# A change to a kernel

A Trainium2 kernel in raw Bass. Each change is traced through the code before it is run; then its result is given, and at the end why.

## The inputs

From the reference program:

~~~python
kernel_name = 'mk_gnn_resnorm_d2_gnn_r16_1a518b'
~~~

The reference program's inputs, by name, type and shape:

~~~text
x: float32 [6250, 128]
src: int32 [106250]
dst: int32 [106250]
edge_attr_32: float32 [106250, 32]
edge_type_2: int32 [106250]
edge_type_8: int32 [106250]
edge_weight: float32 [106250]
L0_gnn_Wq: float32 [128, 128]
L0_gnn_Wk: float32 [128, 128]
L0_gnn_Wv: float32 [128, 128]
L0_gnn_rel_q: float32 [2, 128]
L0_gnn_rel_k: float32 [2, 128]
L0_gnn_rel_v: float32 [2, 128]
L0_gnn_Wt: float32 [32, 128]
L0_gnn_bt: float32 [128]
L0_gnn_Wd1: float32 [2, 64]
L0_gnn_bd1: float32 [64]
L0_gnn_Wd2: float32 [64, 8]
L0_gnn_bd2: float32 [8]
L0_gnn_decay_scale: float32 [8]
L0_gnn_c_mag: float32 []
L0_gnn_hyp_beta: float32 [8]
L0_gnn_logit_alpha: float32 [8]
L0_gnn_Wo: float32 [128, 128]
L0_gnn_bo: float32 [128]
L0_gnn_g1: float32 [128]
L0_gnn_be1: float32 [128]
L0_gnn_g2: float32 [128]
L0_gnn_be2: float32 [128]
L0_gnn_Wf1: float32 [128, 512]
L0_gnn_bf1: float32 [512]
L0_gnn_Wf2: float32 [512, 128]
L0_gnn_bf2: float32 [128]
L1_gnn_task_embedding: float32 [128]
L1_gnn_W_src: float32 [128, 128]
L1_gnn_b_src: float32 [128]
L1_gnn_W_dst: float32 [128, 128]
L1_gnn_b_dst: float32 [128]
L1_gnn_edge_emb: float32 [8, 128]
L1_gnn_att: float32 [4, 32]
L1_gnn_W_out: float32 [128, 128]
L1_gnn_b_out: float32 [128]
L1_gnn_norm_w: float32 [128]
L1_gnn_norm_b: float32 [128]
L1_gnn_W_film: float32 [128, 256]
L1_gnn_b_film: float32 [256]
~~~

## The kernel

This version passes the check below. Parts that the changes do not touch are left out, as marked.

~~~python
import math
from contextlib import ExitStack
import numpy as np
import concourse.bass as bass
from concourse import mybir
F32 = mybir.dt.float32
BF16 = mybir.dt.bfloat16
I32 = mybir.dt.int32
ALU = mybir.AluOpType
ACT = mybir.ActivationFunctionType
AX = mybir.AxisListType
ET = mybir.EngineType
P = 128
D = 128
# ... lines 15 to 17 left out
QS = 4
GROUPS = 4
BIG = 1e30
H0, H1 = 8, 4
# ... lines 22 to 24 left out
R_FIRST, R_LAST = 120, 121
LQ = 8
RQ = 16
JB = 3
W0, W1 = D + H0, D + H1
R0 = 3 * D + H0
LQ0, RQ0, LAG0, NQN = 4, 12, 7, 2
# ... lines 32 to 35 left out
    def __init__(self, sem, per, credit=0):
        self.sem, self.per, self.credit = sem, per, credit
# ... lines 38 to 40 left out
    def __init__(self, eng, sem, base=0):
        self.eng, self.sem, self.base, self.n = eng, sem, base, 0
# ... lines 43 to 52 left out
def bc(ap, axis, n):
    a = ap.unsqueeze(axis)
    shape = list(a.shape)
    shape[axis] = n
    return a.broadcast_to(shape)
# ... lines 58 to 85 left out
class Kept:
    def __init__(self, nc, ctx, io, sz):
        self.io, self.sz = io, sz
        S, nbp = sz.steps, sz.nbp
        def sb(name, shape, dt=F32):
            return ctx.enter_context(nc.sbuf_tensor(name, shape, dt))
        self.tile_block = sb("tile_block", [2, S], I32)
        self.iden = sb("iden", [P, P])
        self.iota = sb("iota_f", [P, P])
        self.part = sb("part", [P, 1])
# ... lines 96 to 153 left out
def stage(nc, ctx, prefix, retired=None):
    def sb(name, shape, dt=F32):
        return ctx.enter_context(nc.sbuf_tensor(f"{prefix}_{name}", shape, dt))
    def pb(name, shape, dt=F32):
        return ctx.enter_context(nc.psum_tensor(f"{prefix}_{name}", shape, dt))
    def sem(name):
        s = ctx.enter_context(nc.semaphore(f"{prefix}_{name}"))
        if retired is not None:
            retired.append(s.num)
        return s
# ... lines 164 to 179 left out
def prepare(nc, k, ctx):
    io, sz = k.io, k.sz
    T, S, NB = sz.tiles, sz.steps, sz.nb
    C = S // P if S % P == 0 else S // P + 1
    sb, pb, sem = stage(nc, ctx, "pre", k.retired)
# ... lines 185 to 216 left out
    loaded, ident, vec, vdone, pool, sched, late, act_s = (sem(n) for n in (
# ... lines 218 to 276 left out
        V = nc.vector
# ... lines 278 to 336 left out
def edge_rows(nc, k, ctx, both_i, bno, scheduled, banks):
    io, sz = k.io, k.sz
    S = sz.steps
    C = S // P
    NX = sz.joins
    sb, pb, sem = stage(nc, ctx, "er", k.retired)
# ... lines 343 to 370 left out
    vec, edge_major, ent_out, rows_done, ends_in, sched2, out, sched2_out, turned, kept, numbered = (sem(m) for m in (
# ... lines 372 to 382 left out
        V = nc.vector
# ... lines 384 to 456 left out
    def on_tensor(pe):
# ... lines 458 to 494 left out
def tables0(nc, k, ctx):
# ... lines 496 to 502 left out
    sb, pb, sem = stage(nc, ctx, "tab", k.retired)
# ... lines 504 to 512 left out
    bias = sb("bias", [BN, 2, 2, D])
# ... lines 514 to 529 left out
    vec, toact, fract, prepared, spread_w = (sem(m) for m in ("vec", "toact", "fract", "prepared", "spread_w"))
# ... lines 531 to 596 left out
        V = nc.vector
# ... lines 598 to 609 left out
        V = nc.vector
# ... lines 611 to 637 left out
        V = nc.vector
# ... lines 639 to 653 left out
    def rows(dve, emptied):
        V = nc.vector
# ... lines 656 to 668 left out
        A = nc.scalar
# ... lines 670 to 731 left out
    def on_tensor(pe, edges, edge_major):
# ... lines 733 to 768 left out
    return dict(early=early, weights=weights, sync=on_sync, first_gpsimd=first_gpsimd, gpsimd=on_gpsimd, first_vector=first_vector, norms=norms, scales=scales,
                rows=rows, scalar=on_scalar, tensor=on_tensor, banks=[*pq, *pkv])
# ... lines 771 to 814 left out
def nth0(i, c, per=1, plus=0):
    v = c * per + plus
    return v if i is None else i * (RQ0 * per) + v
def edges0(nc, k):
    io, sz = k.io, k.sz
    NBP, S, T = sz.nbp, sz.steps, sz.tiles
    W = W0
    NQUAD = S // QS
    GS = LQ0 * QS
    BQ = 1
    with ExitStack() as ctx:
        sb, pb, sem = stage(nc, ctx, "e0", k.retired)
        qm, acc = k.qm, k.acc0
        rows = Carve(k.pair)([P, RQ0 * QS, R0])
        node = [sb(f"node{u}", [P, NQN * QS * P], BF16) for u in range(3)]
# ... lines 830 to 832 left out
        oht = [sb(f"oht{u}", [P, QS * P]) for u in range(3)]
        oh = [sb(f"oh{u}", [P, QS, R_LAST + 1]) for u in range(2)]
        bound = [sb(f"bound{u}", [P, BQ * QS, W]) for u in range(3)]
        lg = [sb(f"lg{u}", [P, H0, GS]) for u in range(3)]
        d2 = [sb(f"d2{u}", [P, GS]) for u in range(3)]
        dist = sb("dist", [P, GS])
        far = sb("far", [P, H0, GS])
# ... lines 840 to 842 left out
        below = sb("below", [P, P])
        ext = sb("ext", [P, P])
        wbd = sb("wbd", [P, QS, D])
        p_t = pb("p_t", [P, QS, D])
# ... lines 847 to 853 stand in the diff
        feat_in = [sem(f"feat_in{u}") for u in range(6)]
        rows_in = k.gathered0
        oht_built, times, points = sem("oht_built"), sem("times"), sem("points")
        keyed, multiplied, squared = sem("keyed"), sem("multiplied"), sem("squared")
# ... lines 858 to 864 stand in the diff
            v = c // LQ0 * per + plus
            return v if i is None else i * (RQ0 // LQ0 * per) + v
        def slot(i, c, ring, per):
            v = per * (c // ring + 1)
            return v if i is None else i * (RQ0 // ring * per) + v
        def whole(emit):
            for c in range(NQUAD + LAG0 + 4):
                emit(None, c)
        with nc.Block() as block:
            @block.sync
            def _(sp):
                tiles = {}
                def load_group(i, c):
                    u = c // LQ0 % 3
                    g = group(i, c)
                    if i is not None or c >= 3 * LQ0:
                        sp.wait_ge(maxed, group(i, c, 1, -2))
                    sp.dma_start(gate[u][:, :], k.d_gate[bass.ds(g * GS, GS), :].unsqueeze(0).broadcast_to([H0, GS, P + 1]))\
                        .then_inc(group_in[u], 16)
                    sp.dma_start(decay[u][:, :], k.d_decay[bass.ds(g * GS, GS), :].rearrange("t (h e) -> h t e", h=H0))\
                        .then_inc(group_in[u], 16)
                def load_node(i, c):
                    u = c // NQN % 3
                    if i is not None or c >= 3 * NQN:
                        sp.wait_ge(oht_built, nth0(i, c - 2 * NQN))
                    g = c // NQN if i is None else i * (RQ0 // NQN) + c // NQN
                    for d, a, b in ((k.d_node, 0, BN), (k.d_type2, BN, P)):
                        rows_of = d.rearrange("(g s) e -> g (s e)", s=NQN * QS)[bass.ds(g, 1), :]
                        sp.dma_start(node[u][a:b, :], rows_of.broadcast_to([b - a, NQN * QS * P])).then_inc(node_in[u], 16)
                def load_feat(i, c):
                    if c % 4 == 1 or c == 0:
                        tiles["of"] = load_steps(nc, k, ET.SP, 0, nth0(i, c, QS), 4 if c else 1)
                    if i is not None or c >= 6:
                        sp.wait_ge(times, nth0(i, c - 5))
# ... lines 899 to 914 left out
                for d, w in ((k.d_bound0, W0), (k.d_bound1, W1)):
                    for c0, c1 in ((0, P - 24), (P - 24, w)):
                        sp.dma_start(d[sz.quads * QS:S, :, c0:c1].rearrange("s k w -> (s k) w"),
                                     k.iden[0:2 * (S - sz.quads * QS), 24:24 + c1 - c0]).then_inc(zeroed, 16)
                for c in range(0, 4, NQN):
# ... lines 920 to 928 left out
            def _(pl):
                def gather(i, c):
                    if i is not None or c >= RQ0:
                        pl.wait_ge(sums, nth0(i, c - RQ0 + 1, 2))
                    apart(pl, k.passed)
                    for t in range(QS):
                        nc.gpsimd.indirect_dma_start(
                            rows[:, c % RQ0 * QS + t, 0:3 * D], None, k.d_table0,
                            bass.IndirectOffsetOnAxis(ap=k.index0[:, c * QS + t:c * QS + t + 1], axis=0))\
                            .then_inc(rows_in[c % RQ0], 16)
                for c in range(sz.quads):
                    gather(None, c)
            @block.vector
# ... lines 942 to 959 stand in the diff
                    r = c % RQ0 * QS
                    key = rows[:, r:r + QS, 0:D]
                    def add(t):
                        if not live(i, a):
                            return
                        if t == 0:
                            dve.wait_ge(evicted, nth0(i, a + 1, 2))
                        to = acc[:, bass.ds(count["blocks"][t], 1), :]
                        dve.wait_ge(vec, count["added"])
                        v.did(V.tensor_tensor(to, to, bound[a // BQ % 3][0:BN, a % BQ * QS + t, :].unsqueeze(1), ALU.add))
                        count["added"] = v.base + v.n
                    m = c - LQ0
                    leveling = c % LQ0 == 0 and live(i, m)
                    m1 = c - 1 - LQ0
                    maxing = c % LQ0 == 1 and live(i, m1)
                    if live(i, c):
                        dve.wait_ge(rows_in[c % RQ0], slot(i, c, RQ0, 16 * QS))
                        dve.wait_ge(times, nth0(i, c + 1))
                        V.tensor_tensor(key, key, p_t[:, :, :], ALU.add).then_inc(keyed, 1)
                    add(0)
                    if live(i, c):
                        dve.wait_ge(keyed, nth0(i, c + 1))
                        dve.wait_ge(points, nth0(i, c + 1))
                        V.tensor_tensor(key, key, p_x[c % 2][:, :, 0:D], ALU.mult).then_inc(multiplied, 1)
                    add(1)
                    if live(i, c):
                        dve.wait_ge(multiplied, nth0(i, c + 1))
# ... lines 987 to 999 stand in the diff
                    if leveling:
                        u = m // LQ0 % 3
                        dve.wait_ge(rooted, group(i, m, 1, 1))
# ... lines 1003 to 1017 stand in the diff
                        v.settle()
                        dve.sem_inc(leveled, 1)
                    if maxing:
                        v.settle()
                        v.did(V.tensor_tensor_scan(fwd[:, :], gate[u][:, 0:P], scaled_l[:, :], -3 * BIG, ALU.add, ALU.max))
                    add(3)
                    if maxing:
                        v.settle()
                        mine = top[m1 // LQ0 % 2]
                        if i is not None or m1 >= 2 * LQ0:
                            dve.wait_ge(kept, group(i, m1, 1, -1))
                        v(V.tensor_tensor_scan(mine[:, ::-1], gate[u][:, 1:P + 1][:, ::-1], fwd[:, ::-1], -3 * BIG,
                                               ALU.add, ALU.max))
                        if i is not None or m1 >= LQ0:
                            dve.wait_ge(exps, group(i, m1))
                        V.tensor_tensor(below[:, :], scaled_l[:, :], mine[:, :], ALU.subtract).then_inc(maxed, 1)
                    if live(i, a):
                        dve.wait_ge(vec, count["added"])
                        dve.sem_inc(added, 1)
# ... lines 1037 to 1044 stand in the diff
                    V.tensor_scalar(k.apart[:, j:j + 1], k.joinf[:, j:j + 1], k.entry[:, bass.ds(tiles[j % 16], 1)], None, ALU.subtract)
                whole(emit)
            @block.scalar
            def _(act):
                A = nc.scalar
                tiles = {}
                def load_feat(i, c):
                    if c % 4 == 1 or c == 0:
                        tiles["of"] = load_steps(nc, k, ET.Activation, 0, nth0(i, c, QS), 4 if c else 1)
                    if i is not None or c >= 6:
                        act.wait_ge(times, nth0(i, c - 5))
                    for t in range(2, QS):
                        j = (c - 1) % 4 * QS + t if c else t
# ... lines 1058 to 1069 stand in the diff
                            if h == 0 and w % BQ == 0 and (i is not None or w >= 3 * BQ):
                                act.wait_ge(added, nth0(i, w - 2 * BQ))
                                n = w // BQ // 3
                                act.wait_ge(bound_out[w // BQ % 3], 16 * n if i is None else i * (RQ0 // BQ // 3 * 16) + 16 * n)
                            t = w % BQ * QS + 2 * h
                            A.copy(bound[w // BQ % 3][0:R_LAST + 1, t:t + 2, :], p_r[h][0:R_LAST + 1, :, 0:W]).then_inc(evicted, 1)
                    if live(i, w):
# ... lines 1077 to 1088 stand in the diff
                        act.wait_ge(squared, nth0(i, c + 1) if live(i, c) else sz.quads)
                        if i is not None or c >= LQ0:
                            act.wait_ge(leveled, group(i, c))
                        A.activation(dist[:, :], d2[c // LQ0 % 3][:, :], ACT.Sqrt).then_inc(rooted, 1)
                    if c % LQ0 == 1 and live(i, c - 1 - LQ0):
                        g = c - 1 - LQ0
                        act.wait_ge(maxed, group(i, g, 1, 1))
                        if i is not None or g >= LQ0:
# ... lines 1097 to 1102 stand in the diff
            @block.tensor
            def _(pe):
                M = nc.tensor.matmul
                held = {}
                pe.wait_ge(weights_in, 16 * QS)
                def edge(i, c):
                    if c % 4 == 1 or c == 0:
                        held["blocks"] = load_steps(nc, k, ET.PE, 1, nth0(i, c, QS), 4 if c else 1)
                    of = [held["blocks"][(c - 1) % 4 * QS + t if c else t] for t in range(QS)]
                    r = c % RQ0 * QS
                    pe.wait_ge(feat_in[c % 6], slot(i, c, 6, 16 * QS))
                    if i is not None or c >= 1:
                        pe.wait_ge(keyed, nth0(i, c))
                    M(p_t[:, :, :].rearrange("p t d -> p (t d)"), feat[c % 6][:, :], wbd[:, :, :].rearrange("p t d -> p (t d)"),
                      start=True, stop=True).then_inc(times, 1)
                    pe.wait_ge(oht_built, nth0(i, c + 1))
                    pe.wait_ge(rows_in[c % RQ0], slot(i, c, RQ0, 16 * QS))
                    if i is not None or c >= 2:
                        pe.wait_ge(squared, nth0(i, c - 1))
                    x = p_x[c % 2]
                    for h in range(2):
                        M(x[:, 2 * h:2 * h + 2, D:2 * D], k.iden[:, :], rows[:, r + 2 * h:r + 2 * h + 2, D:2 * D], start=True, stop=True)
                        for t in range(2 * h, 2 * h + 2):
                            last = M(x[:, t, :], oht[c % 3][:, t * P:(t + 1) * P], qm[:, bass.ds(of[t], 1), :],
                                     start=False, stop=True, skip_group_check=True)
                    last.then_inc(points, 1)
                def emit(i, c):
# ... lines 1130 to 1135 stand in the diff
                            for t in range(2 * h, 2 * h + 2):
                                last = M(p_r[h][0:R_LAST + 1, t - 2 * h, 0:W], oh[w % 2][:, t, :],
                                         rows[:, w % RQ0 * QS + t, 2 * D:R0], start=True, stop=True)
# ... lines 1139 to 1155 stand in the diff
    def __init__(self, nc, k, ctx):
        self.io, self.k = k.io, k
        NBP = k.sz.nbp
        sb, pb, sem = stage(nc, ctx, "w0")
# ... lines 1160 to 1194 left out
def nodes0(nc, k, w):
# ... lines 1196 to 1200 left out
    with ExitStack() as ctx:
        sb, pb, sem = stage(nc, ctx, "n0", k.retired)
# ... lines 1203 to 1223 left out
        bias = sb("bias", [P, 3])
# ... lines 1225 to 1228 left out
        folded, bias_summed, biased, vec = sem("folded"), sem("bias_summed"), sem("biased"), sem("vec")
        normed, turned, lifted = sem("normed"), sem("turned"), sem("lifted")
# ... lines 1231 to 1249 left out
        with nc.Block() as block:
            @block.sync
            def _(sp):
# ... lines 1253 to 1256 left out
                sp.dma_start(xd[BN:P, :, :], bc(k.d_types1, 1, NBP)).then_inc(types_in, 16)
                for t, (b, n) in enumerate(groups):
                    u = t % 2
                    rows = slice(b * BN, (b + n) * BN)
                    sp.wait_ge(x1_made, done(t, "block"))
                    sp.dma_start(k.d_x1[rows, :].rearrange("(b p) d -> p b d", p=BN), x1[u][:, 0:n, :]).then_inc(x1_out[u], 16)
                    sp.wait_ge(rows_made, done(t, "block"))
                    sp.dma_start(k.d_table1[rows, :].rearrange("(b p) d -> p b d", p=BN), srow[u][:, 0:n, :]).then_inc(rows_out[u], 16)
# ... lines 1265 to 1270 left out
            def _(dve):
# ... lines 1272 to 1330 left out
                def scale(t, r, root, p_y, col, to, made):
# ... lines 1332 to 1370 left out
            def _(act):
                A = nc.scalar
                for it in range(NGR + 3):
# ... lines 1374 to 1398 left out
                    if at(it - 3):
# ... lines 1400 to 1404 left out
                        for j in range(n):
                            act.wait_ge(out_summed, b0 + j + 1)
                            A.activation(x1[t % 2][:, j, :], p_out(b0 + j)[0:BN, 2 * W1:2 * W1 + D], ACT.Copy,
                                         scale=r3[:, j:j + 1]).then_inc(x1_made, 1)
# ... lines 1409 to 1429 left out
            def _(pe):
                M = nc.tensor.matmul
                def turn(t):
# ... lines 1433 to 1440 left out
                    last.then_inc(turned, 1)
# ... lines 1442 to 1518 left out
def nth(i, c, per=1, plus=0):
    v = c * per + plus
    return v if i is None else i * (RQ * per) + v
def edges1(nc, k):
    io, sz = k.io, k.sz
    NBP, S = sz.nbp, sz.steps
    W = W1
    NQUAD = S // QS
    with ExitStack() as ctx:
        sb, pb, sem = stage(nc, ctx, "e1", k.retired)
# ... lines 1529 to 1531 left out
        rows = cut([P, RQ * QS, W])
        bound = [cut([P, 4 * QS, W]) for u in range(2)]
        node = [sb(f"node{u}", [P, LQ * QS * P], BF16) for u in range(2)]
        gate = [sb(f"gate{u}", [P, P + 1]) for u in range(2)]
        att = sb("att", [P, D])
        oht = [sb(f"oht{u}", [P, QS * P]) for u in range(4)]
        oh = [sb(f"oh{u}", [P, QS, R_LAST + 1]) for u in range(2)]
        prod = sb("prod", [P, QS, D])
        lg = [sb(f"lg{u}", [P, H1, LQ * QS]) for u in range(2)]
        fwd = sb("fwd", [P, P])
        top = [sb(f"top{u}", [P, P]) for u in range(2)]
        below = sb("below", [P, P])
        ext = sb("ext", [P, P])
# ... lines 1545 to 1552 stand in the diff
        gate_in = [sem(f"gate_in{u}") for u in range(2)]
        rows_in = k.gathered
        oht_built, x_summed, x_read, scaled = sem("oht_built"), sem("x_summed"), sem("x_read"), sem("scaled")
        signs, distanced = sem("signs"), sem("distanced")
        turned, maxed, exps, back, spread = sem("turned"), sem("maxed"), sem("exps"), sem("back"), sem("spread")
        sums, evicted, added = sem("sums"), sem("evicted"), sem("added")
        kept, bound_out = sem("kept"), [sem(f"bound_out{u}") for u in range(2)]
        vec = sem("vec")
# ... lines 1561 to 1564 left out
        def live(i, c):
            return i is not None or 0 <= c < sz.quads
        with nc.Block() as block:
            @block.sync
            def _(sp):
                sp.dma_start(att[:, :], io["L1_gnn_att"].rearrange("h d -> (h d)").partition_broadcast(P)).then_inc(att_in, 16)
                def group_in(i, c):
                    u = c // LQ % 2
                    g = c // LQ if i is None else i * 2 + c // LQ
                    if i is not None or c >= 2 * LQ:
                        sp.wait_ge(oht_built, nth(i, c - LQ))
                    sp.dma_start(node[u][0:BN, :], k.d_node.rearrange("(g s) e -> g (s e)", s=LQ * QS)[bass.ds(g, 1), :]
                                 .broadcast_to([BN, LQ * QS * P])).then_inc(node_in[u], 16)
                    sp.dma_start(node[u][BN:P, :], k.d_type8.rearrange("(g s) e -> g (s e)", s=LQ * QS)[bass.ds(g, 1), :]
                                 .broadcast_to([NT, LQ * QS * P])).then_inc(node_in[u], 16)
                    if i is not None or c >= 2 * LQ:
                        sp.wait_ge(maxed, nth(i, c // LQ - 1) if i is None else i * 2 + (c // LQ - 1))
                    sp.dma_start(gate[u][:, :], k.d_gate[bass.ds(g * (LQ * QS), LQ * QS), :].unsqueeze(0)
                                 .broadcast_to([H1, LQ * QS, P + 1])).then_inc(gate_in[u], 16)
# ... lines 1584 to 1592 left out
            def _(pl):
                def gather(i, c):
                    if i is not None or c >= RQ:
                        pl.wait_ge(sums, nth(i, c - RQ + 1, 2))
                    apart(pl, k.passed)
                    for t in range(QS):
                        r = c % RQ * QS + t
                        nc.gpsimd.indirect_dma_start(
                            rows[:, r, :], None, k.d_table1,
                            bass.IndirectOffsetOnAxis(ap=index1[:, c * QS + t:c * QS + t + 1], axis=0))\
                            .then_inc(rows_in[c % RQ], 16)
                for c in range(sz.quads):
                    gather(None, c)
            @block.vector
            def _(dve):
                V = nc.vector
# ... lines 1609 to 1614 stand in the diff
                counted = {}
                def emit(i, c):
                    w, a = c - LAG, c - LAG - 1
                    g_u = c // LQ % 2
                    v = Chain(dve, vec, counted["base"])
                    mine = lg[g_u][:, :, c % LQ * QS:c % LQ * QS + QS]
                    if live(i, c):
# ... lines 1622 to 1631 stand in the diff
                        v.did(V.tensor_reduce(mine.rearrange("p h t -> p t h"),
# ... lines 1633 to 1642 stand in the diff
                                        p_x[c % 2][:, :, D:W], ALU.add).then_inc(x_read, 1)
                    def add(t):
                        if not live(i, a):
                            return
                        if t == 0:
                            dve.wait_ge(evicted, nth(i, a + 1, 2))
                        to = acc[t % 2][:, bass.ds(counted["blocks"][(a - 1) % 4 * QS + t if a else t], 1), :]
                        v.settle(but=1)
# ... lines 1651 to 1662 stand in the diff
                    add(1)
                    if maxing:
                        v.settle()
                        if i is not None or n >= 1:
# ... lines 1667 to 1671 left out
                    if maxing:
                        if i is not None or m >= LQ:
                            dve.wait_ge(exps, m // LQ if i is None else i * 2 + m // LQ)
                        V.tensor_tensor(below[:, :], p_l[:, :], top[u][:, :], ALU.subtract).then_inc(maxed, 1)
# ... lines 1676 to 1683 left out
            def _(act):
                A = nc.scalar
                def distance(i, c):
                    u = c // LQ % 2
                    if c % LQ == 0:
                        act.wait_ge(node_in[u], 32 * (c // LQ // 2 + 1) if i is None else i * 32 + 32 * (c // LQ // 2 + 1))
                    if i is not None or c >= 4:
                        act.wait_ge(x_summed, nth(i, c - 3))
                    q = c % LQ * QS * P
                    A.activation(oht[c % 4][:, :], node[u][:, q:q + QS * P], ACT.Abs, bias=unpart[:, :]).then_inc(distanced, 1)
                def transposed_onehot(i, c):
                    act.wait_ge(distanced, nth(i, c + 1))
                    A.activation(oht[c % 4][:, :], oht[c % 4][:, :], ACT.Relu, bias=ones[:, :], scale=-1.0).then_inc(oht_built, 1)
                def emit(i, c):
# ... lines 1698 to 1708 stand in the diff
                            if h == 0 and w % 4 == 0 and (i is not None or w >= 8):
                                act.wait_ge(added, nth(i, w - 4))
                                n = w // 8
                                act.wait_ge(bound_out[w // 4 % 2], 16 * n if i is None else i * 32 + 16 * n)
                            t = w % 4 * QS + 2 * h
                            A.copy(bound[w // 4 % 2][0:R_LAST + 1, t:t + 2, :], p_r[h][0:R_LAST + 1, :, 0:W]).then_inc(evicted, 1)
                            if h == 0 and live(i, c + 3):
                                transposed_onehot(i, c + 3)
                        if w % 4 == 3 or not live(i, w + 1):
                            n = w % 4 + 1
                            act.wait_ge(evicted, nth(i, w + 1, 2))
                            act.dma_start(k.d_bound1[bass.ds(nth(i, w - n + 1, QS), n * QS), :, :].rearrange("s k w -> k s w"),
                                          bound[w // 4 % 2][R_FIRST:R_LAST + 1, 0:n * QS, :]).then_inc(bound_out[w // 4 % 2], 16)
                    if live(i, c + 3) and not live(i, w):
                        transposed_onehot(i, c + 3)
                    if c % LQ == 0 and live(i, m):
                        act.wait_ge(maxed, m // LQ + 1 if i is None else i * 2 + (m // LQ + 1))
                        if i is not None or m >= LQ:
                            act.wait_ge(back, m // LQ if i is None else i * 2 + m // LQ)
                        A.activation(ext[:, :], below[:, :], ACT.Exp).then_inc(exps, 1)
                        A.copy(k.tops[:, bass.ds(m // LQ if i is None else i * 2 + m // LQ, 1), :],
                               top[m // LQ % 2][:, 0:P:P - 1].unsqueeze(1)).then_inc(kept, 1)
                act.wait_ge(signs, 2)
                for c in range(3):
                    distance(None, c)
                    transposed_onehot(None, c)
                for u in range(2):
                    A.activation(k.acc1[u], k.part[0:BN, 0:1].unsqueeze(2).broadcast_to([BN, NBP, W]), ACT.Copy, scale=0.0)\
# ... lines 1737 to 1739 left out
            def _(pe):
                M = nc.tensor.matmul
                held = {}
                def edge(i, c):
                    if c % 4 == 1 or c == 0:
                        held["blocks"] = load_steps(nc, k, ET.PE, 1, nth(i, c, QS), 4 if c else 1)
                    pe.wait_ge(oht_built, nth(i, c + 1))
                    pe.wait_ge(rows_in[c % RQ], 16 * QS * (c // RQ + 1) if i is None else i * (16 * QS) + 16 * QS * (c // RQ + 1))
                    if i is not None or c >= 2:
                        pe.wait_ge(x_read, nth(i, c - 1))
                    r = c % RQ * QS
                    x = p_x[c % 2]
                    for h in range(2):
                        M(x[:, 2 * h:2 * h + 2, 0:W], k.iden[:, :], rows[:, r + 2 * h:r + 2 * h + 2, :], start=True, stop=False)
                        for t in range(2 * h, 2 * h + 2):
                            last = M(x[:, t, 0:W], oht[c % 4][:, t * P:(t + 1) * P],
                                     xd[:, bass.ds(held["blocks"][(c - 1) % 4 * QS + t if c else t], 1), :], start=False, stop=(t == 2 * h + 1))
# ... lines 1757 to 1776 stand in the diff
                            for t in range(2 * h, 2 * h + 2):
                                last = M(p_r[h][0:R_LAST + 1, t - 2 * h, 0:W], oh[w % 2][:, t, :],
                                         rows[:, w % RQ * QS + t, :], start=True, stop=True)
                            last.then_inc(sums, 1)
                edge(None, 0)
# ... lines 1782 to 1788 left out
def join_tiles(nc, k, H, W, LS, d_bound, acc, tag, bring=None, centre=None):
    sz = k.sz
    S, TE, NJ = sz.steps, sz.etiles, sz.joins
# ... lines 1792 to 1794 left out
    with ExitStack() as ctx:
        sb, pb, sem = stage(nc, ctx, f"jt{tag}", k.retired)
# ... lines 1797 to 1804 left out
        halves = [cut([P, NJ // 2, BN]), sb("oh", [P, NJ - NJ // 2, BN])]
# ... lines 1806 to 1809 left out
        ids_in, parts_in, vec, lined, below, exps, turned, shared, built, sums = (sem(m) for m in (
            "ids_in", "parts_in", "vec", "lined", "below", "exps", "turned", "shared", "built", "sums"))
        adds = {}
        def oh(j):
# ... lines 1814 to 1816 left out
        with nc.Block() as block:
# ... lines 1818 to 1830 left out
            def _(dve):
                V = nc.vector
                v = Chain(dve, vec)
                if centre is not None:
                    V.tensor_scalar(centre.cen[:, :], k.iden[:, :], -1.0 / D, None, ALU.add).then_inc(centre.cen_made, 1)
# ... lines 1836 to 1849 left out
                dve.wait_ge(turned, 1)
                val = parts[:, :, 0:D].rearrange("p t (h d) -> p t h d", h=H)
                share = p_w[:, 0:TE * H].rearrange("p (t h) -> p t h", h=H)
                v.did(V.tensor_tensor(val, val, bc(share, 3, D // H), ALU.mult))
                V.tensor_tensor(parts[:, :, D:D + H], parts[:, :, D:D + H], share, ALU.mult).then_inc(shared, 1)
# ... lines 1855 to 1867 left out
            def _(act):
                act.wait_ge(below, 1)
                nc.scalar.activation(ids[:, :], ids[:, :], ACT.Exp).then_inc(exps, 1)
                if centre is not None:
                    for n, (c, m) in enumerate(centre.chunks()):
                        act.wait_ge(centre.mixed, n + 1)
                        nc.scalar.copy(centre.xT[:, c:c + m], p_c[:, n % 4, 0:m]).then_inc(centre.centred, 1)
            @block.tensor
            def _(pe):
# ... lines 1877 to 1881 left out
                pe.wait_ge(exps, 1)
                for t in range(TE):
                    last = nc.tensor.transpose(p_w[:, t * H:(t + 1) * H], ids[:, t * P:(t + 1) * P], k.iden[0:H, 0:H])
                last.then_inc(turned, 1)
# ... lines 1886 to 1913 left out
class Weights1:
    def __init__(self, nc, k, ctx):
        self.io, self.k = k.io, k
        NBP = k.sz.nbp
        sb, pb, sem = stage(nc, ctx, "w1")
# ... lines 1919 to 1941 left out
def nodes1(nc, k, w):
    io, sz = k.io, k.sz
    NBP = sz.nbp
    W = D + H1
# ... lines 1946 to 1950 left out
    with ExitStack() as ctx:
        sb, pb, sem = stage(nc, ctx, "n1", k.retired)
# ... lines 1953 to 1970 left out
        tb, film_mm, toact, th, folded, vec = (sem(m) for m in ("tb", "film_mm", "toact", "th", "folded", "vec"))
        normed, turned, lifted, summed = sem("normed"), sem("turned"), sem("lifted"), sem("summed")
# ... lines 1973 to 2195 left out
~~~

## The check

Each version is built for the chip and then run in the instruction-level simulator with its race detector on. The run must end, and the outputs must be finite and agree with the reference within bounds. A version can fail by a data race, a semaphore race, a deadlock, NaN or inf, wrong values, a read of memory that it has not written, or a refusal by the build. The simulator fills memory that was never written with NaN and refuses most reads of bytes that still belong to an earlier tile. The race detector takes semaphore waits and drains, with what follows from them, as order. Queue order serves between TensorE's matmuls and transposes, except in the row-tile case below; on another engine it does not order a compute instruction's write after an earlier compute instruction's read, whatever the distance. It also counts as data races, when nothing orders them, two engines on one PSUM bank and 32-partition quadrant, reads included; two matmuls from different row tiles of one tiling mode into one bank and quadrant; and two Pool instructions in which different Q7 cores both read or both write the same 16 partitions, the cores being counted from each operand's start partition. A wait on an engine's compute instruction covers its earlier compute instructions. Most reads of SBUF or PSUM bytes last written under another tensor's name are refused, padding included.

## Change 1, to the kernel above

~~~diff
--- before.py
+++ after.py
@@ -847,7 +847,9 @@
         p_x = [pb(f"p_x{u}", [P, QS, 2 * D]) for u in range(2)]
         p_r = [pb(f"p_r{u}", [P, 2, 256]) for u in range(2)]
         p_le = pb("p_le", [P, 512])
-        p_l, p_e = p_le[:, 0:P], p_le[:, 2 * P:3 * P]
+        p_l, p_iota = p_le[:, 0:P], p_le[:, P:P + R_LAST + 1]
+        p_e = p_le[:, 2 * P:3 * P]
+        unpart, ones = sb("unpart", [P, 1]), sb("ones", [P, 1])
         weights_in, ready = sem("weights_in"), sem("ready")
         node_in, group_in, bound_out = ([sem(f"{m}{u}") for u in range(3)] for m in ("node_in", "group_in", "bound_out"))
         kept, zeroed = sem("kept"), sem("zeroed")
@@ -858,7 +860,7 @@
         rooted, leveled, turned, maxed, exps = sem("rooted"), sem("leveled"), sem("turned"), sem("maxed"), sem("exps")
         back, spread, scaled, sums, evicted, added = (sem(m) for m in (
             "back", "spread", "scaled", "sums", "evicted", "added"))
-        vec = sem("vec")
+        vec, signs, distanced = sem("vec"), sem("signs"), sem("distanced")
         def live(i, c):
             return i is not None or 0 <= c < sz.quads
         def group(i, c, per=1, plus=0):
@@ -942,18 +944,12 @@
             def _(dve):
                 V = nc.vector
                 v = Chain(dve, vec)
+                V.tensor_scalar(unpart[:, :], k.part[:, :], -1.0, None, ALU.mult).then_inc(signs, 1)
+                V.memset(ones[:, :], 1.0).then_inc(signs, 1)
                 V.memset(wbd[:, :, :], 0.0).then_inc(ready, 1)
+                v(V.tensor_copy(p_iota, k.iota[:, 0:R_LAST + 1]))
                 v.did(V.memset(acc, 0.0))
                 count = {"base": v.n, "added": v.n}
-                def transposed_onehot(i, c):
-                    u = c // NQN % 3
-                    if c % NQN == 0:
-                        dve.wait_ge(node_in[u], slot(i, c, 3 * NQN, 32))
-                    if i is not None or c >= 3:
-                        dve.wait_ge(points, nth0(i, c - 2))
-                    q = c % NQN * QS * P
-                    V.tensor_scalar(oht[c % 3][:, :], node[u][:, q:q + QS * P], k.part[:, :], None, ALU.is_equal)\
-                        .then_inc(oht_built, 1)
                 def emit(i, c):
                     w, a = c - LAG0, c - LAG0 - 2
                     v = Chain(dve, vec, count["base"])
@@ -987,13 +983,15 @@
                         mine = lg[c // LQ0 % 3][:, :, c % LQ0 * QS:c % LQ0 * QS + QS]
                         v.did(V.tensor_reduce(mine.rearrange("p h t -> p t h"),
                                               key.rearrange("p t (h d) -> p t h d", h=H0), AX.X, ALU.add))
-                    if live(i, c + 2):
-                        transposed_onehot(i, c + 2)
                     add(2)
+                    if maxing:
+                        dve.wait_ge(turned, group(i, m1, 1, 1))
                     if live(i, w):
+                        if w % LQ0 == 0:
+                            dve.wait_ge(back, group(i, w, 1, 1))
                         if i is not None or w >= 2:
                             dve.wait_ge(sums, nth0(i, w - 1, 2))
-                        V.tensor_tensor(oh[w % 2][:, :, :], bc(k.iota[:, 0:R_LAST + 1], 1, QS),
+                        V.tensor_tensor(oh[w % 2][:, :, :], bc(p_iota, 1, QS),
                                         bc(k.code[:, bass.ds(nth0(i, w, QS), QS)], 2, R_LAST + 1), ALU.is_equal)
                     if live(i, a + 1):
                         upcoming = load_steps(nc, k, ET.DVE, 1, nth0(i, a + 1, QS), 1)
@@ -1003,15 +1001,15 @@
                         v.did(V.tensor_tensor(far[:, :, :], bc(k.heads[:, 1, :], 2, GS), bc(dist[:, :], 1, H0), ALU.mult))
                     if maxing:
                         u = m1 // LQ0 % 3
-                        dve.wait_ge(turned, group(i, m1, 1, 1))
                         dve.wait_ge(group_in[u], slot(i, m1, RQ0, 16 * 2))
                         v.did(V.tensor_tensor(scaled_l[:, :], p_l, decay[u][:, :], ALU.mult))
                     if live(i, w):
+                        r = w % RQ0 * QS
                         if w % LQ0 == 0:
-                            dve.wait_ge(spread, group(i, w, 1, 1))
-                        r = w % RQ0 * QS
+                            V.tensor_copy(rows[:, r:r + GS, 3 * D:R0], p_e.rearrange("p (h t) -> p t h", h=H0)).then_inc(spread, 1)
                         val = rows[:, r:r + QS, 2 * D:3 * D].rearrange("p t (h d) -> p t h d", h=H0)
-                        V.tensor_tensor(val, val, bc(rows[:, r:r + QS, 3 * D:R0], 3, D // H0), ALU.mult).then_inc(scaled, 1)
+                        share = p_e.rearrange("p (h t) -> p t h", h=H0)[:, w % LQ0 * QS:w % LQ0 * QS + QS, :]
+                        V.tensor_tensor(val, val, bc(share, 3, D // H0), ALU.mult).then_inc(scaled, 1)
                     if leveling:
                         v.settle()
                         v.did(V.tensor_tensor(lg[u][:, :, :], lg[u][:, :, :], far[:, :, :], ALU.add))
@@ -1037,8 +1035,6 @@
                     if live(i, a + 1):
                         count["blocks"] = upcoming
                     count["base"] += v.n
-                for c in range(2):
-                    transposed_onehot(None, c)
                 for j in range(k.sz.joins):
                     if j % 16 == 0:
                         tiles = load_joins(nc, k, ET.DVE, 0, j, k.sz.etiles)
@@ -1058,12 +1054,19 @@
                         act.dma_start(feat[c % 6][t * TE_ROWS:(t + 1) * TE_ROWS, :],
                                       io["edge_attr"][bass.ds(tiles["of"][j], 1), :, :].rearrange("a r e -> (a r) e"))\
                             .then_inc(feat_in[c % 6], 16)
+                def distance(i, c):
+                    u = c // NQN % 3
+                    if c % NQN == 0:
+                        act.wait_ge(node_in[u], slot(i, c, 3 * NQN, 32))
+                    if i is not None or c >= 3:
+                        act.wait_ge(points, nth0(i, c - 2))
+                    q = c % NQN * QS * P
+                    A.activation(oht[c % 3][:, :], node[u][:, q:q + QS * P], ACT.Abs, bias=unpart[:, :]).then_inc(distanced, 1)
+                def transposed_onehot(i, c):
+                    act.wait_ge(distanced, nth0(i, c + 1))
+                    A.activation(oht[c % 3][:, :], oht[c % 3][:, :], ACT.Relu, bias=ones[:, :], scale=-1.0).then_inc(oht_built, 1)
                 def emit(i, c):
-                    w, m1 = c - LAG0 - 1, c - 3 - LQ0
-                    if c % LQ0 == 3 and live(i, m1):
-                        act.wait_ge(back, group(i, m1, 1, 1))
-                        r = m1 % RQ0 * QS
-                        A.copy(rows[:, r:r + GS, 3 * D:R0], p_e.rearrange("p (h t) -> p t h", h=H0)).then_inc(spread, 1)
+                    w = c - LAG0 - 1
                     if live(i, w):
                         for h in range(2):
                             act.wait_ge(sums, nth0(i, w, 2, h + 1))
@@ -1077,12 +1080,16 @@
                         act.wait_ge(evicted, nth0(i, w + 1, 2))
                         act.dma_start(k.d_bound0[bass.ds(nth0(i, w, QS), QS), :, :].rearrange("s k w -> k s w"),
                                       bound[w % 3][R_FIRST:R_LAST + 1, :, :]).then_inc(bound_out[w % 3], 16)
+                    if live(i, c + 3):
+                        distance(i, c + 3)
                     if live(i, c):
                         act.wait_ge(multiplied, nth0(i, c + 1))
                         for t in range(QS):
                             last = A.activation(p_x[c % 2][:, t, D:2 * D], p_x[c % 2][:, t, D:2 * D], ACT.Square,
                                                 accum_out=d2[c // LQ0 % 3][:, c % LQ0 * QS + t:c % LQ0 * QS + t + 1])
                         last.then_inc(squared, 1)
+                    if live(i, c + 3):
+                        transposed_onehot(i, c + 3)
                     if live(i, c + 5):
                         load_feat(i, c + 5)
                     if c % LQ0 == LQ0 - 1 and live(i, c - LQ0 + 1):
@@ -1097,6 +1104,10 @@
                             act.wait_ge(back, group(i, g))
                         A.activation(ext[:, :], below[:, :], ACT.Exp).then_inc(exps, 1)
                         A.copy(k.tops[:, bass.ds(group(i, g), 1), :], top[g // LQ0 % 2][:, 0:P:P - 1].unsqueeze(1)).then_inc(kept, 1)
+                act.wait_ge(signs, 2)
+                for c in range(3):
+                    distance(None, c)
+                    transposed_onehot(None, c)
                 for c in range(5):
                     load_feat(None, c)
                 whole(emit)
@@ -1130,6 +1141,18 @@
                     w = c - LAG0 - 1
                     if live(i, w):
                         pe.wait_ge(scaled, nth0(i, w + 1))
+                    if c % LQ0 == 1 and live(i, c - 1 - LQ0):
+                        g = c - 1 - LQ0
+                        pe.wait_ge(leveled, group(i, g, 1, 1))
+                        nc.tensor.transpose(p_l, lg[g // LQ0 % 3][:, :, :].rearrange("p h t -> p (h t)"), k.iden[:, :])\
+                            .then_inc(turned, 1)
+                    if c % LQ0 == 3 and live(i, c - 3 - LQ0):
+                        g = c - 3 - LQ0
+                        pe.wait_ge(exps, group(i, g, 1, 1))
+                        nc.tensor.transpose(p_e, ext[:, :], k.iden[:, :]).then_inc(back, 1)
+                    if live(i, w):
+                        if w % LQ0 == 0:
+                            pe.wait_ge(spread, group(i, w, 1, 1))
                         for h in range(2):
                             if i is not None or w >= 1:
                                 pe.wait_ge(evicted, nth0(i, w, 2, h - 1))
@@ -1139,17 +1162,6 @@
                             last.then_inc(sums, 1)
                     if live(i, c + 1):
                         edge(i, c + 1)
-                    if c % LQ0 == 0 and live(i, c - LQ0):
-                        g = c - LQ0
-                        pe.wait_ge(leveled, group(i, g, 1, 1))
-                        nc.tensor.transpose(p_l, lg[g // LQ0 % 3][:, :, :].rearrange("p h t -> p (h t)"), k.iden[:, :])\
-                            .then_inc(turned, 1)
-                    if c % LQ0 == 2 and live(i, c - 2 - LQ0):
-                        g = c - 2 - LQ0
-                        pe.wait_ge(exps, group(i, g, 1, 1))
-                        if i is not None or g >= LQ0:
-                            pe.wait_ge(spread, group(i, g))
-                        nc.tensor.transpose(p_e, ext[:, :], k.iden[:, :]).then_inc(back, 1)
                 edge(None, 0)
                 whole(emit)
 class Weights0:
@@ -1545,8 +1557,9 @@
         unpart, ones = sb("unpart", [P, 1]), sb("ones", [P, 1])
         p_x = [pb(f"p_x{u}", [P, QS, 256]) for u in range(2)]
         p_r = [pb(f"p_r{u}", [P, 2, 256]) for u in range(2)]
-        p_l = pb("p_l", [P, 512])[:, 0:P]
-        p_e = pb("p_e", [P, 512])[:, 0:P]
+        p_li, p_ee = pb("p_l", [P, 512]), pb("p_e", [P, 512])
+        p_l, p_iota = p_li[:, 0:P], p_li[:, P:P + R_LAST + 1]
+        p_e = p_ee[:, 0:P]
         index1 = k.index1
         att_in, zeroed = sem("att_in"), sem("zeroed")
         node_in = [sem(f"node_in{u}") for u in range(2)]
@@ -1609,6 +1622,7 @@
                 v = Chain(dve, vec)
                 V.tensor_scalar(unpart[:, :], k.part[:, :], -1.0, None, ALU.mult).then_inc(signs, 1)
                 V.memset(ones[:, :], 1.0).then_inc(signs, 1)
+                v(V.tensor_copy(p_iota, k.iota[:, 0:R_LAST + 1]))
                 dve.wait_ge(att_in, 16)
                 v(V.tensor_scalar(att[:, :], att[:, :], 0.8, None, ALU.mult))
                 pre = v.n
@@ -1622,10 +1636,14 @@
                         dve.wait_ge(x_summed, nth(i, c + 1))
                         v.did(V.scalar_tensor_tensor(prod[:, :, :], p_x[c % 2][:, :, 0:D], 0.0, bc(att[:, :], 1, QS),
                                                      ALU.max, ALU.mult))
+                    m = c - LQ
+                    maxing = c % LQ == 0 and live(i, m)
+                    if maxing:
+                        dve.wait_ge(turned, m // LQ + 1 if i is None else i * 2 + (m // LQ + 1))
                     if live(i, w):
                         if i is not None or w >= 2:
                             dve.wait_ge(sums, nth(i, w - 1, 2))
-                        V.tensor_tensor(oh[w % 2][:, :, :], bc(k.iota[:, 0:R_LAST + 1], 1, QS),
+                        V.tensor_tensor(oh[w % 2][:, :, :], bc(p_iota, 1, QS),
                                         bc(k.code[:, bass.ds(nth(i, w, QS), QS)], 2, R_LAST + 1), ALU.is_equal)
                     if live(i, c):
                         v.settle()
@@ -1633,10 +1651,13 @@
                                           prod[:, :, :].rearrange("p t (h d) -> p t h d", h=H1), AX.X, ALU.add))
                     if live(i, w):
                         if w % LQ == 0:
-                            dve.wait_ge(spread, w // LQ + 1 if i is None else i * 2 + (w // LQ + 1))
+                            dve.wait_ge(back, w // LQ + 1 if i is None else i * 2 + (w // LQ + 1))
                         r = slice(w % RQ * QS, w % RQ * QS + QS)
                         val = rows[:, r, 0:D].rearrange("p t (h d) -> p t h d", h=H1)
-                        V.tensor_tensor(val, val, bc(rows[:, r, D:W], 3, D // H1), ALU.mult).then_inc(scaled, 1)
+                        if w % LQ == 0:
+                            V.tensor_copy(rows[:, w % RQ * QS:w % RQ * QS + LQ * QS, D:W], p_e.rearrange("p (h t) -> p t h", h=H1)).then_inc(spread, 1)
+                        share = p_e.rearrange("p (h t) -> p t h", h=H1)[:, w % LQ * QS:w % LQ * QS + QS, :]
+                        V.tensor_tensor(val, val, bc(share, 3, D // H1), ALU.mult).then_inc(scaled, 1)
                     if live(i, c):
                         v.settle()
                         V.tensor_tensor(mine.rearrange("p h t -> p t h"), mine.rearrange("p h t -> p t h"),
@@ -1651,12 +1672,9 @@
                         v.did(V.tensor_tensor(to, to, bound[a // 4 % 2][0:BN, a % 4 * QS + t, :].unsqueeze(1), ALU.add))
                     if live(i, a) and (a % 4 == 1 or a == 0):
                         counted["blocks"] = load_steps(nc, k, ET.DVE, 1, nth(i, a, QS), 4 if a else 1)
-                    m = c - LQ
-                    maxing = c % LQ == 0 and live(i, m)
                     if maxing:
                         u = m // LQ % 2
                         n = m // LQ // 2
-                        dve.wait_ge(turned, m // LQ + 1 if i is None else i * 2 + (m // LQ + 1))
                         dve.wait_ge(gate_in[u], 16 * (n + 1) if i is None else i * 16 + 16 * (n + 1))
                         v(V.tensor_tensor_scan(fwd[:, :], gate[u][:, 0:P], p_l[:, :], -3 * BIG, ALU.add, ALU.max))
                     add(0)
@@ -1698,11 +1716,6 @@
                     w, m = c - LAG, c - LQ
                     if live(i, c + 3):
                         distance(i, c + 3)
-                    if c % LQ == 1 and live(i, c - 1 - LQ):
-                        m = c - 1 - LQ
-                        act.wait_ge(back, m // LQ + 1 if i is None else i * 2 + (m // LQ + 1))
-                        r0 = m % RQ * QS
-                        A.copy(rows[:, r0:r0 + LQ * QS, D:W], p_e[:, :].rearrange("p (h t) -> p t h", h=H1)).then_inc(spread, 1)
                     if live(i, w):
                         for h in range(2):
                             act.wait_ge(sums, nth(i, w, 2, h + 1))
@@ -1757,20 +1770,21 @@
                     last.then_inc(x_summed, 1)
                 def emit(i, c):
                     w, m = c - LAG, c - LQ
-                    if live(i, c + 1):
-                        edge(i, c + 1)
                     if c % LQ == 0 and live(i, m):
                         pe.wait_ge(x_read, nth(i, m + LQ) if live(i, m + LQ - 1) else sz.quads)
                         nc.tensor.transpose(p_l[:, :], lg[m // LQ % 2][:, :, :].rearrange("p h t -> p (h t)"), k.iden[:, :])\
                             .then_inc(turned, 1)
+                    if live(i, c + 1):
+                        edge(i, c + 1)
+                    if live(i, w):
+                        pe.wait_ge(scaled, nth(i, w + 1))
                     if c % LQ == 1 and live(i, c - 1 - LQ):
                         m = c - 1 - LQ
                         pe.wait_ge(exps, m // LQ + 1 if i is None else i * 2 + (m // LQ + 1))
-                        if i is not None or m >= LQ:
-                            pe.wait_ge(spread, m // LQ if i is None else i * 2 + m // LQ)
-                        nc.tensor.transpose(p_e[:, :], ext[:, :], k.iden[:, :]).then_inc(back, 1)
+                        nc.tensor.transpose(p_e, ext[:, :], k.iden[:, :]).then_inc(back, 1)
                     if live(i, w):
-                        pe.wait_ge(scaled, nth(i, w + 1))
+                        if w % LQ == 0:
+                            pe.wait_ge(spread, w // LQ + 1 if i is None else i * 2 + (w // LQ + 1))
                         for h in range(2):
                             if i is not None or w >= 1:
                                 pe.wait_ge(evicted, nth(i, w, 2, h - 1))
~~~

### Trace

1. Hunks in order.
 - e0 allocation: `p_iota` = columns 128:250 of `p_le`, beside `p_l` (0:128) and `p_e` (256:384); new `unpart`, `ones`.
 - e0 semaphores: `signs`, `distanced` added.
 - e0 vector: writes `unpart`, `ones`, `p_iota`; loses `transposed_onehot`; `oh` reads `p_iota`; waits on `turned` and `back` come earlier; the copy into `rows[..., 3D:R0]` and the inc of `spread` move to VectorE; `share` is read from `p_e`.
 - e0 scalar: loses the `spread` copy; builds `oht` with Abs then Relu.
 - e0 tensor: both transposes move between the `scaled` wait and the sums; a `spread` wait is added.
 - e1 allocation: `p_iota` beside `p_l`; `p_e` keeps its own bank.
 - e1 vector: `p_iota` copy, `turned` wait earlier, `back` wait, copy to `rows[..., D:W]`, `share` from `p_e`.
 - e1 scalar: loses its `spread` copy.
 - e1 tensor: `p_l` transpose before `edge`; `p_e` transpose after the `scaled` wait; `spread` waited before the sums.

2. Space and legality. `p_t` takes 1 bank, `p_x` 4, `p_r` 2, `p_le` 1, which is 8 as before. SBUF growth is two `[P, 1]` tensors. `p_iota` is 122 fp32 columns ending at 250, below `p_e` at 256. `oh` has one PSUM input (`p_iota`) and one SBUF input (`k.code`); `val * share` has one of each; the Trainium skill's PSUM page allows one PSUM input to VectorE. All are fp32. In e0 `share` is `[P,4,8]` broadcast to `[P,4,8,16]`, matching `val`. Legal.

3. Does `p_iota` survive the transposes into its bank? They write columns 0:128 and 256:384. The PSUM page says that starting an accumulation clears bits over the bank, not data, and unwritten bytes remain readable by VectorE. The same holds for `p_e` in e0, now read at w=3 (c=10) after the next `p_l` transpose at c=9. Closed.

4. e0 bank conflict on `p_le`, with LQ0=4 and LAG0=7. VectorE at c works on w=c-7, TensorE on w=c-8.
 - First `p_l` transpose: c=5, g=0. It waits `leveled` ≥ 1, raised in vector emit 4 after a settle; the `p_iota` copy is earlier on that queue and counted in `vec`.
 - First `p_e` transpose: c=7, waits `exps` ≥ 1, which follows `maxed` of vector emit 5 and hence the read of `p_l`. The first `oh` is at vector c=7, w=0, after `dve.wait_ge(back, group(i, w, 1, 1))`, value 1.
 - Middle: c=9. TensorE waits `scaled` ≥ 2, from vector emit 8 (w=1). That instruction follows emit 8's `oh`, and no `p_le` read follows it in emit 8. Vector emit 9 waits `turned` ≥ 2 before `oh`.
 - c=11: TensorE waits `scaled` ≥ 4 (w=3, emit 10), so all `share` reads of group 0 are over; vector emit 11 waits `back` ≥ 2 before `oh`.
 ScalarE no longer touches the bank. Closed, tail included: a dead `maxing` has no transpose either.

5. e0 rows. The vector copy at w writes columns 3D:R0 for quads w to w+3; gathers write 0:3D only. Earlier ring users w-12 to w-9 are read by sums, and `sums` ≥ 2(w-1) has been waited. TensorE waits `spread` before quad w's sums. The copy and the multiply touch different columns. Closed.

6. e0 one-hot on ScalarE. `act.wait_ge(signs, 2)` precedes the first bias read. `distance(c)` overwrites `oht[c%3]` after `points` ≥ c-2, which covers quad c-3. Relu waits `distanced`. For integer ids |x-p| is 0 or at least 1, so Relu(1-|x-p|) is the equality. `load_node` waits `oht_built` ≥ c-4, which covers quad c-5, the last user of that node slot. Closed.

7. Can e0 deadlock? Vector emit 7 needs `back` from TensorE emit 7, which needs `exps` from scalar emit 5, which needs `maxed` from vector emit 5, which needs `turned` from TensorE emit 5, which needs `leveled` from vector emit 4. Scalar emit c needs `points` of quad c, issued in TensorE emit c-1. `edge(c+1)` needs `oht_built` for quad c+1 (scalar emit c-2), `squared` through c-1 (scalar emit c-1) and `keyed` for quad c, which precedes every new wait in vector emit c. Each chain goes back. Scalar's preamble needs node chunks 0 and 2, both in SP's `range(0, 4, NQN)`. The rest of SP's loop is left out, so its placing of later loads is not shown.

8. e1 bank of `p_l`, LQ=8. At c%8==0 TensorE waits `x_read` ≥ c, raised in vector emit c-1, after its `oh`. Vector emit c waits `turned` before `oh`. In a partial last group `x_read` stops at `sz.quads`, but TensorE emit c-1 has already waited `scaled` for the same w as vector emit c-1, which follows that `oh`. Closed.

9. e1 `p_e`: is there a cycle? TensorE now does `pe.wait_ge(scaled, nth(i, w + 1))` and then the transpose for g=c-9, while vector waits `back` for group w before `scaled` when w%8==0. Both use w=c-LAG, so w=g+9-LAG. If LAG were 9, w would equal g and the two would block at c=9. If LAG is 10, w=g-1: the wait covers exactly the last `share` read of the previous group, and vector takes `back` one emit later. If LAG were 11, the last `share` read would be uncovered. LAG's definition is left out.

10. What do printed lines say about LAG? The e0 pair has the same shape with w=g-1, exactly tight. The removed e0 code transposed `p_e` one emit before vector used ScalarE's copy of it in `rows`; the e1 counterpart transposes at g+9, giving use at g+10. This supports 10 without proving it.

11. e1 with w=g-1. First trip: c=9, w=-1, no `scaled` wait, `exps` ≥ 1 from scalar emit 8; vector emit 10 waits `back` ≥ 1, copies, multiplies; TensorE emit 10 waits `scaled` ≥ 1 and `spread` ≥ 1. Next: c=17 waits `scaled` ≥ 8, so group 0's eight shares are read before `p_e` is overwritten. The copy into D:W for quads w to w+7 follows `x_summed` for far later quads, so `edge` has finished with those bytes; sums read them after `spread`. Closed under that value.

12. Weighing. No fault follows from the printed lines. The riskiest new access is the `p_iota` read beside the transposes, closed in e0 by the `scaled` wait and the early `turned` and `back` waits. The remaining hazard is the e1 order of `scaled` before the `p_e` transpose, a deadlock only if LAG is 9. The forecast is a pass, with deadlock the next likeliest outcome.

Verdict before the run: it passes the check (chance of passing: 72 in 100).

### Result

The version passed the check. It also gave the right result on a Trainium2 chip.

## Why change 1 passed

A near version failed with a data race:

~~~text
PsumBankConflict: PSUM bank conflict (core 0): DVE READ(e0_p_le) and the earlier PE WRITE(e0_p_le) both use PSUM bank 7, partitions 0-31, and nothing orders them: the earlier instruction is PE instruction #707 and engine DVE is only synchronized with PE instructions through #706.
Prior Instruction I-35350 :  PE Matmult wait:S[e0_exps]>=1 out=[dt.float32@e0_p_le_set+256:[[512, 128], [1, 128]]] in=[dt.float32@iden_set:[[128, 128], [1, 128]], dt.float32@e0_ext_set:[[128, 128], [1, 128]]] start_tensor_calc=True stop_tensor_calc=True is_transpose=True tile_size=(128, 128) tile_position=(0, 0)  update:S[e0_back]++1
[cut]
~~~

From that version to this one (the hunks that bear on the fault; 8 others are left out):

~~~diff
--- before.py
+++ after.py
@@ -985,5 +985,9 @@
                                               key.rearrange("p t (h d) -> p t h d", h=H0), AX.X, ALU.add))
                     add(2)
+                    if maxing:
+                        dve.wait_ge(turned, group(i, m1, 1, 1))
                     if live(i, w):
+                        if w % LQ0 == 0:
+                            dve.wait_ge(back, group(i, w, 1, 1))
                         if i is not None or w >= 2:
                             dve.wait_ge(sums, nth0(i, w - 1, 2))
@@ -998,13 +1002,12 @@
                     if maxing:
                         u = m1 // LQ0 % 3
-                        dve.wait_ge(turned, group(i, m1, 1, 1))
                         dve.wait_ge(group_in[u], slot(i, m1, RQ0, 16 * 2))
                         v.did(V.tensor_tensor(scaled_l[:, :], p_l, decay[u][:, :], ALU.mult))
                     if live(i, w):
+                        r = w % RQ0 * QS
                         if w % LQ0 == 0:
-                            dve.wait_ge(back, group(i, w, 1, 1))
-                        r = w % RQ0 * QS
+                            V.tensor_copy(rows[:, r:r + GS, 3 * D:R0], p_e.rearrange("p (h t) -> p t h", h=H0)).then_inc(spread, 1)
                         val = rows[:, r:r + QS, 2 * D:3 * D].rearrange("p t (h d) -> p t h d", h=H0)
-                        share = p_e[w // LQ0 % 2].rearrange("p (h t) -> p t h", h=H0)[:, w % LQ0 * QS:w % LQ0 * QS + QS, :]
+                        share = p_e.rearrange("p (h t) -> p t h", h=H0)[:, w % LQ0 * QS:w % LQ0 * QS + QS, :]
                         V.tensor_tensor(val, val, bc(share, 3, D // H0), ALU.mult).then_inc(scaled, 1)
                     if leveling:
@@ -1143,4 +1142,14 @@
                     if live(i, w):
                         pe.wait_ge(scaled, nth0(i, w + 1))
+                    if c % LQ0 == 1 and live(i, c - 1 - LQ0):
+                        g = c - 1 - LQ0
+                        pe.wait_ge(leveled, group(i, g, 1, 1))
+                        nc.tensor.transpose(p_l, lg[g // LQ0 % 3][:, :, :].rearrange("p h t -> p (h t)"), k.iden[:, :])\
+                            .then_inc(turned, 1)
+                    if c % LQ0 == 3 and live(i, c - 3 - LQ0):
+                        g = c - 3 - LQ0
+                        pe.wait_ge(exps, group(i, g, 1, 1))
+                        nc.tensor.transpose(p_e, ext[:, :], k.iden[:, :]).then_inc(back, 1)
+                    if live(i, w):
                         if w % LQ0 == 0:
                             pe.wait_ge(spread, group(i, w, 1, 1))
@@ -1154,16 +1163,4 @@
                     if live(i, c + 1):
                         edge(i, c + 1)
-                    if c % LQ0 == 0 and live(i, c - LQ0):
-                        g = c - LQ0
-                        pe.wait_ge(leveled, group(i, g, 1, 1))
-                        nc.tensor.transpose(p_l, lg[g // LQ0 % 3][:, :, :].rearrange("p h t -> p (h t)"), k.iden[:, :])\
-                            .then_inc(turned, 1)
-                    if c % LQ0 == 2 and live(i, c - 2 - LQ0):
-                        g = c - 2 - LQ0
-                        pe.wait_ge(exps, group(i, g, 1, 1))
-                        if i is not None or g >= 2 * LQ0:
-                            pe.wait_ge(spread, group(i, g, 1, -1))
-                            pe.wait_ge(scaled, nth0(i, g - LQ0))
-                        nc.tensor.transpose(p_e[g // LQ0 % 2], ext[:, :], k.iden[:, :]).then_inc(back, 1)
                 edge(None, 0)
                 whole(emit)
~~~

The tightest place is PSUM bank 7 in e0. `p_l`, `p_iota` and `p_e` all lie in `p_le`, and every `oh` build now makes VectorE read that bank. Disjoint columns do not help: the Trainium skill's PSUM page and the check both treat two engines in one bank and quadrant as a conflict.

The near version shows the missing order. Its named instruction waits `S[e0_exps]>=1` and writes `e0_p_le` at +256, so it is group 0's `p_e` transpose, issued in TensorE emit 6. The first VectorE read of the bank after that is likely the `oh` of w=0 in emit 7. There `dve.wait_ge(back, group(i, w, 1, 1))` stood after the `oh`, and VectorE was synchronized only through #706, not #707.

The passing version puts that wait before the `oh`, and `dve.wait_ge(turned, group(i, m1, 1, 1))` as well. The opposite direction is covered by moving both transposes one emit later, still behind `pe.wait_ge(scaled, nth0(i, w + 1))`: at c=9 this needs 2, at c=11 it needs 4. Each value comes from the previous vector emit, after its `oh` and `share` reads. The removed ScalarE copy leaves only two engines on the bank.

The trace in hindsight. The forecast was right.

Step 4 decided it: its c=5, 7, 9 and 11 values recount, and its c=7 case is the place where the near version failed.

Step 1 says that VectorE's e0 wait on `back` comes earlier, but in change 1 that wait is new and replaces one on `spread`.

Step 7 is loose in "node chunks 0 and 2": `range(0, 4, NQN)` gives c = 0 and 2, which are chunks 0 and 1 by `c // NQN`. The loop's body is left out, so what it loads rested on a guess.

Step 12 is false in "a deadlock only if LAG is 9": with w = g+9-LAG, any smaller LAG with w live blocks as well.

Steps 9 to 11 rested on LAG, which is left out. The pass rules out that deadlock and fits the assumed 10; it also settles the unseen SP loads of step 7.

To carry over. When a constant is moved into a PSUM bank that TensorE still writes, check each read of it in both directions by bank and quadrant: a wait for the last transpose before the read, and a wait by the next transpose for that read.
